# A change to a kernel

A Trainium2 kernel in raw Bass for eight cores. Each change is traced through the code before it is run; then its result is given, and at the end why.

## The inputs

From the reference program:

~~~python
kernel_name = 'mk_sandwich_d1_jaxref_2048_308333'
def setup_inputs(seed: int = 0):
    np.random.seed(seed)
    _w = jnp.asarray
    def _L0_attn_setup():
        import jax, jax.numpy as jnp
        import numpy as np
        B, S, DM = (2, 2048, 2048)
        H, KVH, HD = (16, 4, 128)
        REP = H // KVH
        ROPE_BASE = 10000.0
        EPS = 1e-06
        def _rope_tables(seq_len, dim):
            inv_freq = 1.0 / ROPE_BASE ** (jnp.arange(0, dim, 2, dtype=jnp.float32) / dim)
            t = jnp.arange(seq_len, dtype=jnp.float32)
            freqs = jnp.outer(t, inv_freq)
            emb = jnp.concatenate([freqs, freqs], -1)
            return (jnp.cos(emb), jnp.sin(emb))
        def _rotate_half(x):
            d = x.shape[-1] // 2
            return jnp.concatenate([-x[..., d:], x[..., :d]], axis=-1)
        key = jax.random.key(seed)
        k0, k1, k2, k3, k4 = jax.random.split(key, 5)
        w = lambda k, o, i: jax.random.normal(k, (o, i), jnp.float32) * (1.0 / np.sqrt(i))
        return {'x': jax.random.normal(k0, (B, S, DM), jnp.float32), 'Wq': w(k1, H * HD, DM), 'Wk': w(k2, KVH * HD, DM), 'Wv': w(k3, KVH * HD, DM), 'Wo': w(k4, DM, H * HD)}
    _L0_attn_in = _L0_attn_setup()
    def _L0_ffn_setup():
        import jax, jax.numpy as jnp
        import numpy as np
        EPS = 1e-08
        def _quantize(w):
            gamma = jnp.mean(jnp.abs(w))
            return jnp.clip(jnp.round(w / (gamma + EPS)), -1.0, 1.0)
        def _bitlinear(x, w):
            return jnp.matmul(x, _quantize(w).T)
        key = jax.random.key(seed)
        k1, k2, k3, k4 = jax.random.split(key, 4)
        d, h = (2048, 5632)
        x = jax.random.normal(k1, (4, 2048, d), dtype=jnp.float32)
        w1 = jax.random.normal(k2, (h, d), dtype=jnp.float32)
        w2 = jax.random.normal(k3, (h, d), dtype=jnp.float32)
        w3 = jax.random.normal(k4, (d, h), dtype=jnp.float32)
        return {'x': x, 'w1': w1, 'w2': w2, 'w3': w3}
    _L0_ffn_in = _L0_ffn_setup()
    _d = {
        "L0_attn_x": _L0_attn_in["x"],
        "L0_attn_Wq": _L0_attn_in["Wq"],
        "L0_attn_Wk": _L0_attn_in["Wk"],
        "L0_attn_Wv": _L0_attn_in["Wv"],
        "L0_attn_Wo": _L0_attn_in["Wo"],
        "L0_ffn_w1": _L0_ffn_in["w1"],
        "L0_ffn_w2": _L0_ffn_in["w2"],
        "L0_ffn_w3": _L0_ffn_in["w3"],
    }
    _x0 = _d["L0_attn_x"]
    _d["L0_attn_x"] = jax.random.normal(jax.random.fold_in(jax.random.key(seed), 1), (8, 2048, 2048), dtype=_x0.dtype)
    del _x0
    return _d
~~~

## The kernel

This version passes the check below. Parts that the changes do not touch are left out, as marked.

~~~python
import numpy as np
import ml_dtypes
from contextlib import ExitStack
import concourse.bass as bass
import concourse.mybir as mybir
from concourse.bass_utils import run_bass_kernel_spmd
from concourse.alu_op_type import AluOpType as OP
F32 = mybir.dt.float32
BF16 = mybir.dt.bfloat16
FP8 = mybir.dt.float8e4
AF = mybir.ActivationFunctionType
AXL = mybir.AxisListType
BF = ml_dtypes.bfloat16
S, D, HD = 2048, 2048, 128
NT = 16
HFF = 5632
NHC = HFF // 128
NW = HFF * D
EPS_LN, EPS_ATT, EPS_Q = 1e-5, 1e-6, 1e-8
NU = 80
LAG = 22
NPAIR = 44
ARENA_F32 = 52984
Q0 = 0
XN = 65536
KF = 131072
VT = 147456
RING = 163840
WB = 180224
CS = 188416
TMP = 196608
FIX = 208896
W3Q = 65536
TX = 65536
GATE = 114688
PU = KF + 6144
WS1 = KF
QS1 = VT
HIDO = VT + 8192
QS0 = 188416
WS0 = 196608
EARLY = 196608
W3T = 202752
SB = 204800
# ... lines 45 to 47 left out
OD = 40960
class Pieces:
    def __init__(self):
        self.rows = []
# ... lines 52 to 55 left out
        gam = iter(range(176))
        def put(place, eng, kind, idx):
            n = len(self.rows)
            self.rows.append((eng, kind, idx))
            self.at.setdefault(place, []).append(n)
            tot[eng] += 1
            self.cnt.append(dict(tot))
            if kind != "gam":
                self.cast[(kind, idx)] = tot[eng]
        def gamma(place, engs):
            for e in engs:
                k = next(gam, None)
                if k is not None:
                    put(place, e, "gam", k)
# ... lines 70 to 103 left out
        self.slot, self.use, self.prev = [], [], []
# ... lines 105 to 111 left out
    def of(self, place, eng):
        return [n for n in self.at.get(place, []) if self.rows[n][0] == eng]
PC = Pieces()
NPC = len(PC.rows)
NRA, NRD = PC.cnt[-1]["A"], PC.cnt[-1]["D"]
def q_unit(r):
    if r < 16:
        return r % 4, r // 4
    return 4 + 4 * ((r - 16) // 16) + r % 4, (r // 4) % 4
def upd_count(j):
    return 15 * (j // 16) + min(j % 16 + 1, 15)
PLAIN = [(0, 0), (0, 1), (0, 2), (1, 0), (1, 1), (1, 2), (0, 3), (1, 3)]
ORDER = [(1, 0), (6, 0), (5, 0), (1, 1), (6, 1), (5, 1), (7, 0), (2, 0), (4, 0), (7, 1), (3, 0),
         (2, 1), (4, 1), (3, 1)]
OUTS = [(1, 2), (0, 0), (1, 0), (1, 3), (0, 2), (0, 1), (1, 1), (0, 3)]
BANKS = {1: 0, 2: 0, 6: 1, 7: 1, 5: 2, 3: 2, 4: 3}
NCU = 8 + 14 * (NPAIR - 1)
def strip_of(p):
    return (p // 2) % 2, 2 * (p // 4) + p % 2
def done_u(m, prod, j):
    return 8 + 14 * (m - 1) + ORDER.index((prod, j)) + 1
def end_u(m):
    return 8 + 14 * m
def nth(m, j):
    return 2 * (m - 1) + j + 1
def hid_n(m, k, tb):
    return 8 * ((m - 1) // 2) + OUTS.index((k, tb)) + 1
def sig_n(m, k, tb):
    return 8 * (m // 2 - 1) + OUTS.index((k, tb)) + 1
G3_AT, Q3_AT = {}, {}
_k = 0
for _m in range(1, 19):
    G3_AT[_m] = list(range(_k, min(_k + (2 if _m % 2 else 3), NHC)))
    _k += len(G3_AT[_m])
P_G3 = 19
for _m in range(20, 42):
    Q3_AT[_m] = [2 * (_m - 20), 2 * (_m - 20) + 1]
G3_NTH, _c = {}, {0: 0, 1: 0}
for _m in G3_AT:
    for _k in G3_AT[_m]:
        _c[_m % 2] += 1
        G3_NTH[_k] = (_m % 2, _c[_m % 2])
class Strips:
    def __init__(self):
        self.rows = [("q", p) for p in range(4)]
        for m in range(1, NPAIR):
# ... lines 158 to 161 left out
        self.slot, self.use, self.prev = [], [], []
# ... lines 163 to 171 left out
        self.signs, c = {}, 0
        for row in self.rows:
# ... lines 174 to 176 left out
SC = Strips()
def build_nc():
    nc = bass.Bass("TRN2", target_bir_lowering=False)
    def ext(name, shape, dt=F32):
        return nc.dram_tensor(name, shape, dt, kind="ExternalInput").ap()
# ... lines 182 to 191 left out
    y = nc.dram_tensor("y", [S, D], F32, kind="ExternalOutput").ap()
    x1s = nc.dram_tensor("x1s", [S, D], F32, kind="Internal").ap()
    w3f = nc.dram_tensor("w3f", [NHC, 128, 2048], FP8, kind="Internal").ap()
    hids = nc.dram_tensor("hids", [8, 128, NHC, 256], BF16, kind="Internal").ap()
    with ExitStack() as ctx:
        big = ctx.enter_context(nc.sbuf_tensor("arena", [128, ARENA_F32], F32))
        psa = ctx.enter_context(nc.psum_tensor("psa", [128, 2048], F32))
        psb = ctx.enter_context(nc.psum_tensor("psb", [128, 2048], F32))
        arena = big[:]
        def sem(name):
            return ctx.enter_context(nc.semaphore(name))
        def f32(off, cols):
            return arena[:, off // 4:off // 4 + cols]
        def b16(off, cols):
            return arena[:, off // 4:off // 4 + cols // 2].bitcast(BF16)
        def f8(off, cols):
            return arena[:, off // 4:off // 4 + cols // 4].bitcast(FP8)
        def bank(k, c0=0, n=512):
            t = psa if k < 4 else psb
            return t[:, 512 * (k % 4) + c0:512 * (k % 4) + c0 + n]
        def bank16(k):
            return bank(k).bitcast(BF16)
        def after(eng, s, n):
            if n > 0:
                eng.wait_ge(s, n)
# ... lines 217 to 242 left out
        mv2, lnv2, rstd2 = col[:, 8:10], col[:, 10:11], col[:, 11:12]
        nmr = col[:, 12:13]
        eps_ln, eps_ln4, eps_at = col[:, 13:14], col[:, 14:15], col[:, 15:16]
        gsum = col[:, 16:19]
        thr = col[:, 20:26]
# ... lines 248 to 250 left out
        cring = [f32(RING + 8192 * n, 2048) for n in range(3)] + [f32(EARLY, 2048)]
        qop = [[b16(q + 4096 * k, 2048) for k in range(2)] for q in (QS0, QS1)]
        wsum = [[b16(w + 2048 * k, 1024) for k in range(3)] for w in (WS0, WS1)]
        sb = b16(SB, 2048)
        w3t = f8(W3T, 2048)
# ... lines 256 to 267 left out
        def strip(g, h):
            if g == 3:
                return b16([WB, WB + 4096, KF, KF + 4096][h], 2048)
            return b16(49152 + 4096 * h, 2048)
        def unit_strip(r):
            return strip(None if r < 16 else (r - 16) // 16, r % 4)
        def qchunk(g, i):
            return q_all[:, 4 * g:4 * g + 4, 128 * i:128 * i + 128]
        def hv(ap):
            return ap.rearrange("p (h t) -> p h t", t=128)
# ... lines 278 to 294 left out
        b_r1, b_nm, b_xb, b_x1 = sem("b_r1"), sem("b_nm"), sem("b_xb"), sem("b_x1")
        b_bn2, b_st2, b_ln2, b_r2 = sem("b_bn2"), sem("b_st2"), sem("b_ln2"), sem("b_r2")
# ... lines 297 to 299 left out
        c_sgn, c_q = sem("c_sgn"), sem("c_q")
        c_g3 = [sem("c_g3_dve"), sem("c_g3_act")]
        c_u, c_sig0, c_sig, c_hid = sem("c_u"), sem("c_sig0"), sem("c_sig"), sem("c_hid")
# ... lines 303 to 306 left out
        w_st = sem("w3_st")
# ... lines 308 to 310 left out
        h_first = sem("hid_first")
# ... lines 312 to 315 left out
        BR = [0, 1, 2, 7, 3, 4]
        PB = [1, 2, 0]
        def parts(t):
            return 4 if t == NT - 1 else 1
        ND = [sum(parts(t) for t in range(k)) for k in range(NT + 1)]
        block = ctx.enter_context(nc.Block())
        @block.sync
        def _(sp):
            def load_piece(n):
# ... lines 325 to 342 left out
                else:
                    sp.wait_ge(r_dve, PC.cnt[p]["D"])
                sp.dma_start(out=ring[sl], in_=src).then_inc(r_ld[sl], 16)
            def load_pieces(place):
                for n in PC.at.get(place, []):
                    load_piece(n)
# ... lines 349 to 359 left out
            def load_strip(n):
# ... lines 361 to 370 left out
                        sp.wait_ge(r_dve, NRD)
                    elif SC.slot[n] == 2:
                        sp.wait_ge(b_tr, 32)
                    else:
                        sp.wait_ge(b_u, 8)
                        sp.wait_ge(b_cp, 8)
                elif SC.rows[p][0] == "g":
                    who, c = G3_NTH[SC.rows[p][1]]
                    sp.wait_ge(c_g3[who], c)
                elif SC.rows[p][0] == "w":
                    sp.wait_ge(c_q, SC.signs[SC.rows[p]])
                else:
                    sp.wait_ge(c_sgn, SC.signs[SC.rows[p]])
                sl = SC.slot[n]
                sp.dma_start(out=cring[sl], in_=src).then_inc(s_ld[sl], 16)
            for i in range(NT):
                if i == 9:
                    load_strip(0)
                if i == 13:
                    load_strip(1)
                load_pieces(("b", i))
            for n in range(2, len(SC.rows)):
                load_strip(n)
            def load_x1(t):
                if t < 2:
                    sp.wait_ge(c_u, NCU)
                    sp.wait_ge(x1_st[t], 128)
                else:
                    sp.wait_ge(d_y, ND[t - 1])
                sp.dma_start(out=x1d[t % 2], in_=x1s[128 * t:128 * t + 128, :]).then_inc(x1_ld[t % 2], 16)
            sp.wait_ge(h_st[0], 16 * 20)
            sp.wait_ge(h_st[1], 16 * 20)
            sp.wait_ge(c_sgn, 2 * NHC + NHC)
            sp.wait_ge(c_g3[0], 44 - 18)
            sp.wait_ge(c_g3[1], 18)
            sp.dma_start(out=hbuf[0][:, 0:40], in_=hids[0, :, 0:40]).then_inc(h_first, 16)
            def load_w3(n, lo, hi):
                sp.dma_start(out=w3q[:, lo:hi], in_=w3f[lo:hi].rearrange("h p o -> p h o")).then_inc(w_ld[n], 16)
            sp.wait_ge(w_st, 16 * NHC)
            sp.wait_ge(c_u, done_u(NPAIR - 1, 5, 1))
            load_w3(0, 0, 8)
            load_w3(1, 8, 16)
            sp.wait_ge(c_u, done_u(NPAIR - 1, 4, 1))
            load_w3(2, 16, 24)
            sp.wait_ge(c_u, NCU)
            sp.wait_ge(c_hid, 4 * NHC)
            for n in range(3, 6):
                load_w3(n, 8 * n, min(8 * n + 8, NHC))
# ... lines 419 to 433 left out
        def _(pool):
# ... lines 435 to 442 left out
            for i in range(NT):
                pool.wait_ge(b_x1, i + 1)
                pool.dma_start(out=x1s[128 * i:128 * i + 128, :], in_=ob[i % 2]).then_inc(x1_st[i % 2], 16)
                if i + 2 < NT:
                    pool.dma_start(out=xr[i % 2], in_=x0[128 * (i + 2):128 * (i + 3), :]).then_inc(
                        xr_ld[i % 2], 16)
            def store_hid(m, k):
                hc = 2 * (m // 2) + k
                pool.wait_ge(c_hid, max(hid_n(m, k, tb) for tb in range(4)))
                pool.dma_start(out=hids[:, :, hc, :].rearrange("a p t -> p a t"),
                               in_=hout[k].rearrange("p (a t) -> p a t", t=256)).then_inc(h_st[k], 16)
            def store_w3(k):
                pool.wait_ge(c_q, SC.signs[("w", k)])
                pool.dma_start(out=w3f[k], in_=w3t).then_inc(w_st, 16)
            for m in range(1, NPAIR + 1):
                if m >= 2 and (m - 1) % 2 == 1:
                    store_hid(m - 1, 1)
                    store_hid(m - 1, 0)
                for k in Q3_AT.get(m - 1, [])[1:]:
                    store_w3(k)
                for k in Q3_AT.get(m, [])[:1]:
                    store_w3(k)
            for t in range(NT):
                n = D // parts(t)
                for k in range(parts(t)):
                    pool.wait_ge(d_y, ND[t] + k + 1)
                    pool.dma_start(out=y[128 * t:128 * t + 128, n * k:n * k + n],
                                   in_=od[t % 2][:, n * k:n * k + n]).then_inc(y_st[t % 2], 16)
        @block.tensor
        def _(pe):
            def transposes(src, banks, s, first_wait):
                for half in range(2):
                    first_wait(half)
                    for k in range(8):
                        d = 8 * half + k
                        mm = pe.transpose(bank16(banks[half])[:, 128 * k:128 * k + 128],
                                          src[:, 128 * d:128 * d + 128], ident)
                    mm.then_inc(s, 1)
            def t1(i):
                pe.wait_ge(a_xn, i + 1)
                if i == 0:
                    pe.wait_ge(c_ld, 16)
                def banks_free(half):
                    after(pe, a_xnt, 2 * (i - 2) + half + 1)
                transposes(xnb[i % 2], (4, 5) if i % 2 == 0 else (6, 7), a_tr, banks_free)
            def v_unit(i):
                pe.wait_ge(a_xnt, 2 * i + 2)
                if i == 0:
                    pe.wait_ge(r_act, PC.cast[("wv", 7)])
                after(pe, a_v, i - 1)
                for d in range(16):
                    mm = pe.matmul(bank((i + 1) % 2), xn_all[:, i // 4, d, 128 * (i % 4):128 * (i % 4) + 128],
                                   wvb[:, 512 * d:512 * d + 512], start=(d == 0), stop=(d == 15))
                mm.then_inc(a_pv, 1)
# ... lines 497 to 503 left out
            def unit_mms(r, d0, d1):
                w = unit_strip(r)
                tb = q_unit(r)[1]
                for d in range(d0, d1):
                    mm = pe.matmul(bank(PB[r % 3]), w[:, 128 * d:128 * d + 128], xn_all[:, tb, d],
                                   start=(d == 0), stop=False, skip_group_check=True)
                return mm
            def rot(r):
                pe.wait_ge(a_cs, r + 1)
                pe.matmul(bank(PB[r % 3]), perm, qs, start=False, stop=True,
                          skip_group_check=True).then_inc(a_rot, 1)
            def scores(j):
                g, i = j // 16, j % 16
                pe.wait_ge(a_fin, 16 + 16 * g + 4 * (i // 4) + 4)
                after(pe, t_m, j)
                pe.matmul(bank(3), kf_all[:, g, 128 * i:128 * i + 128], qchunk(g, i),
                          start=True, stop=True).then_inc(t_s, 1)
            def state(j):
                g, i = j // 16, j % 16
                if i == 15:
                    return
                pe.wait_ge(t_ke, j // 4 + 1)
                if j > 0:
                    pe.wait_ge(t_st, upd_count(j - 1))
                kt = ktok[(j // 4) % 2][:, 128 * (i % 4):128 * (i % 4) + 128]
                pe.matmul(bank(6, 0, 128), kt, v_all[:, i, 128 * g:128 * g + 128],
                          start=(i == 0), stop=False, skip_group_check=True)
                pe.matmul(bank(6, 128, 128), kt, ones,
                          start=False, stop=False, skip_group_check=True).then_inc(t_sc, 1)
            def num_den(j):
                g, i = j // 16, j % 16
# ... lines 535 to 548 left out
            def k_tokens(b):
                after(pe, t_ke, b)
                pe.wait_ge(a_fin, 16)
                for k in range(4):
                    i = 4 * (b % 4) + k
                    mm = pe.transpose(bank16(7)[:, 128 * k:128 * k + 128],
                                      kf_all[:, b // 4, 128 * i:128 * i + 128], ident)
                mm.then_inc(t_kt, 1)
# ... lines 557 to 582 left out
            def wo_mm(i, oc, b, u):
                return pe.matmul(bank(BR[u % 6]), q_all[:, oc, 128 * i:128 * i + 128],
                                 wo_t[:, oc, 512 * b:512 * b + 512], start=(oc == 0), stop=(oc == 15))
# ... lines 586 to 611 left out
            def t2(i, banks):
                pe.wait_ge(b_xn, i + 1)
                def banks_free(half):
                    after(pe, b_xnt, 2 * (i - 1) + half + 1)
                transposes(xn2[i % 2], banks, b_tr, banks_free)
# ... lines 617 to 637 left out
            def sum_mm(bk, w):
                pe.wait_ge(g_sum, w + 1)
                pe.matmul(bank(bk, 0, 1), onesf, gsum[:, w:w + 1], start=True, stop=True).then_inc(g_mm, 1)
# ... lines 641 to 661 left out
            def weights(m, prod):
                qa, qb = qop[m % 2]
                s1, s2, s4 = wsum[m % 2]
                return {1: qa[:, 0:1024], 2: qa[:, 1024:2048], 3: s4, 4: qb[:, 1024:2048], 5: s1, 6: s2,
                        7: qb[:, 0:1024]}[prod]
            def tokens(prod, j, d):
                if prod in (4, 5, 6):
                    return tx[{5: 1, 6: 2, 4: 4}[prod]][:, d, 512 * j:512 * j + 512]
                c = 512 * j + (1024 if prod in (3, 7) else 0)
                return q_all[:, d + (8 if prod in (2, 3) else 0), c:c + 512]
# ... lines 672 to 709 left out
            def ffn2_mm(t, b, hc):
                return pe.matmul(bank(4 * (t % 2) + b), hbuf[(t // 2) % 2][:, hc, 128 * (t % 2):128 * (t % 2) + 128],
                                 w3q[:, hc, 512 * b:512 * b + 512], start=(hc == 0), stop=(hc == NHC - 1))
            for t in range(NT):
# ... lines 714 to 730 left out
                if t == 1:
                    pe.wait_ge(c_hid, 4 * NHC)
                for b in range(4):
                    after(pe, d_cp, 4 * (t - 2) + b + 1)
# ... lines 735 to 738 left out
        def _(act):
            def use_pieces(place, lo=0, hi=9):
                for n in PC.of(place, "A")[lo:hi]:
                    _, kind, k = PC.rows[n]
                    act.wait_ge(r_ld[PC.slot[n]], 16 * PC.use[n])
                    src = ring[PC.slot[n]]
                    if kind == "gam":
                        act.activation(src, src, AF.Abs, accum_out=gcol[:, k:k + 1]).then_inc(r_act, 1)
                        continue
                    if kind == "wv":
                        dst = wvb[:, 1024 * k:1024 * k + 1024]
                    elif kind == "wk":
                        dst = strip(None, k // 2)[:, 1024 * (k % 2):1024 * (k % 2) + 1024]
                    elif kind == "wq":
                        g, h = k // 8, (k // 2) % 4
                        if g < 3:
                            act.wait_ge(a_p, 13 + 16 * g + h)
                        elif h < 2:
                            act.wait_ge(a_tr, 32)
                        else:
                            act.wait_ge(t_s, 32)
                        dst = strip(g, h)[:, 1024 * (k % 2):1024 * (k % 2) + 1024]
                    else:
                        act.wait_ge(a_p, 68 + 4 * (k // 8))
                        dst = wo_t[:, k // 2, 1024 * (k % 2):1024 * (k % 2) + 1024]
                    act.copy(dst, src).then_inc(r_act, 1)
            def rstd1(i):
                act.wait_ge(a_stat, i + 1)
                act.activation(lnv[i % 2], mv[i % 2][:, 1:2], AF.Ln, bias=eps_ln).then_inc(a_ln, 1)
                act.wait_ge(a_ln, i + 1)
                act.activation(rstd[i % 2], lnv[i % 2], AF.Exp, scale=-0.5).then_inc(a_rstd, 1)
            def evict1(i):
                for half in range(2):
                    act.wait_ge(a_tr, 2 * i + half + 1)
                    act.copy(xn_all[:, i // 4, 8 * half:8 * half + 8, 128 * (i % 4):128 * (i % 4) + 128],
                             hv(bank16((4 if i % 2 == 0 else 6) + half))).then_inc(a_xnt, 1)
            def copy_v(i):
                act.wait_ge(a_pv, i + 1)
                act.copy(v_all[:, i], bank((i + 1) % 2)).then_inc(a_v, 1)
# ... lines 778 to 791 left out
            def copy_qb(r):
                act.wait_ge(a_p, r + 1)
                after(act, a_cs, r - 1)
                act.copy(qb[r % 2], bank(PB[r % 3])).then_inc(a_qb, 1)
            def exp_r(r):
                act.wait_ge(a_rot, r + 1)
                after(act, a_fin, r)
                act.activation(ex, bank(PB[r % 3]), AF.Exp).then_inc(a_exp, 1)
            def recip(j):
                act.wait_ge(t_nd, j + 1)
                after(act, t_o, j)
                act.activation(rc, bank(5), AF.Ln, bias=eps_at).then_inc(t_ln, 1)
                act.wait_ge(t_ln, j + 1)
                act.activation(rc, rc, AF.Exp, scale=-1.0).then_inc(t_x, 1)
            for r in range(NU + 7):
                if 1 <= r <= NU:
# ... lines 808 to 813 left out
            def copy_o(i, b):
                u = 4 * i + b
                act.wait_ge(b_u, u + 1)
                if b == 0:
                    if i < 2:
                        act.wait_ge(t_s, 64)
                    else:
                        act.wait_ge(x1_st[i % 2], 16 * (i // 2))
                        act.wait_ge(b_xn, i - 1)
                act.copy(ob[i % 2][:, 512 * b:512 * b + 512], bank(BR[u % 6])).then_inc(b_cp, 1)
            def rstd_o(i):
                act.wait_ge(b_st1, i + 1)
                act.activation(lnv[0], mv[0][:, 1:2], AF.Ln, bias=eps_ln).then_inc(b_ln1, 1)
                act.wait_ge(b_ln1, i + 1)
                act.activation(rstd[0], lnv[0], AF.Exp, scale=-0.5).then_inc(b_r1, 1)
            def x_bias(i):
                act.wait_ge(b_nm, i + 1)
                act.wait_ge(xr_ld[i % 2], 16 * (i // 2 + 1))
                act.activation(xr[i % 2], xr[i % 2], AF.Identity, bias=nmr).then_inc(b_xb, 1)
            def rstd_x1(i):
                act.wait_ge(b_st2, i + 1)
                act.activation(lnv2, mv2[:, 1:2], AF.Ln, bias=eps_ln4, scale=4.0).then_inc(b_ln2, 1)
                act.wait_ge(b_ln2, i + 1)
                act.activation(rstd2, lnv2, AF.Exp, scale=-0.5).then_inc(b_r2, 1)
            def evict2(i):
                for half in range(2):
                    act.wait_ge(b_tr, 2 * i + half + 1)
                    act.copy(q_all[:, 8 * half:8 * half + 8, 128 * i:128 * i + 128],
                             hv(bank16(((5, 6) if i < 15 else (3, 7))[half]))).then_inc(b_xnt, 1)
            def signs(row):
                kind, k = row
                n = SC.n[row]
                c = SC.signs[row]
                act.wait_ge(s_ld[SC.slot[n]], 16 * SC.use[n])
                src = cring[SC.slot[n]]
                if kind == "q":
                    m = k // 2
                    w = m % 2
                    if k % 2 == 0 and m < 2:
                        act.wait_ge(g_thr, m + 1)
                    if m == 1:
                        act.wait_ge(b_x1, 15)
                    elif m >= 2:
                        act.wait_ge(c_u, end_u(m - 2))
                    dst = qop[m % 2][k % 2]
                else:
                    w = 2
                    if k == 0:
                        act.wait_ge(g_thr, 3)
                if kind == "q":
                    act.activation(dst, src, AF.Sign, bias=thr[:, 2 * w:2 * w + 1])
                after(act, c_q, c - 1)
                b = 2 * w + (1 if kind == "q" else 0)
                act.activation(sb, src, AF.Sign, bias=thr[:, b:b + 1]).then_inc(c_sgn, 1)
            for b in range(4):
                copy_o(0, b)
            use_pieces(("b", 0))
            for i in range(1, NT + 1):
                rstd_o(i - 1)
                x_bias(i - 1)
                if i >= 2:
                    evict2(i - 2)
                if i in (12, 14, 16):
# ... lines 877 to 885 left out
            def sigmoid0(k, tb):
                act.wait_ge(c_u, PLAIN.index((k, tb)) + 1)
                act.activation(gate[k][tb], bank(4 * k + tb), AF.Sigmoid).then_inc(c_sig0, 1)
            def keep_p1(m, j):
                act.wait_ge(c_u, done_u(m, 1, j))
                if m == 1:
                    act.wait_ge(x1_st[1], 128)
                    act.wait_ge(x1_st[0], 128)
                    act.wait_ge(b_xn, 16)
                elif m % 2 == 0:
                    act.wait_ge(c_hid, hid_n(m - 1, 1, 2 + j))
                else:
                    act.wait_ge(s_u3, nth(m - 1, j))
                act.copy(p1[j], bank(4 * j)).then_inc(s_p1, 1)
            def sigmoid(m, k, tb):
                if m % 2:
                    return
                j = tb % 2
                if (k, tb // 2) == (0, 0):
                    act.wait_ge(c_u, done_u(m, 2, j))
                    act.wait_ge(c_hid, hid_n(m - 1, k, tb))
                    src = bank(4 * j)
                else:
                    made = {(1, 1): s_c22, (1, 0): s_c21, (0, 1): s_c12}[(k, tb // 2)]
                    act.wait_ge(made, nth(m, j))
                    src = gate[k][tb]
                act.activation(gate[k][tb], src, AF.Sigmoid).then_inc(c_sig, 1)
            def abs_sum(k):
                n = SC.n[("g", k)]
                act.wait_ge(s_ld[SC.slot[n]], 16 * SC.use[n])
                src = cring[SC.slot[n]]
                act.activation(src, src, AF.Abs, accum_out=gcol[:, 176 + k:177 + k]).then_inc(c_g3[1], 1)
            sigmoid0(0, 0)
            signs(("q", 3))
# ... lines 920 to 922 left out
            for m in range(1, NPAIR):
# ... lines 924 to 928 left out
                    signs(("q", 2 * m + 2))
                keep_p1(m, 1)
                if m + 1 < NPAIR:
                    signs(("q", 2 * m + 3))
                if w3:
                    signs(("w", w3[0]))
                sigmoid(m, 1, 2)
                sigmoid(m, 0, 0)
                sigmoid(m, 1, 0)
                if w3:
                    signs(("w", w3[1]))
                for k, tb in OUTS[3:7]:
                    sigmoid(m, k, tb)
                if m % 2 == 1:
                    for k in G3_AT.get(m, []):
                        abs_sum(k)
            def copy_d(t, b):
                act.wait_ge(d_u, 4 * t + b + 1)
                if b == 0:
                    after(act, y_st[t % 2], 16 * (t // 2))
                    if t < 2:
                        act.wait_ge(c_u, NCU)
                act.copy(od[t % 2][:, 512 * b:512 * b + 512], bank(4 * (t % 2) + b)).then_inc(d_cp, 1)
            def rstd_d(t):
                act.wait_ge(d_st, t + 1)
                act.activation(lnv[0], mv[0][:, 1:2], AF.Ln, bias=eps_ln).then_inc(d_ln, 1)
                act.wait_ge(d_ln, t + 1)
                act.activation(rstd[0], lnv[0], AF.Exp, scale=-0.5).then_inc(d_r, 1)
            def bias_d(t):
                act.wait_ge(d_nm, t + 1)
                act.wait_ge(x1_ld[t % 2], 16 * (t // 2 + 1))
                n = D // parts(t)
                for c in range(0, D, n):
                    act.activation(x1d[t % 2][:, c:c + n], x1d[t % 2][:, c:c + n], AF.Identity,
                                   bias=nmr).then_inc(d_xb, 1)
            for t in range(NT + 1):
                if t < NT:
# ... lines 966 to 973 left out
        def _(dve):
# ... lines 975 to 979 left out
            def use_pieces(place, lo=0, hi=9):
                for n in PC.of(place, "D")[lo:hi]:
                    k = PC.rows[n][2]
                    dve.wait_ge(r_ld[PC.slot[n]], 16 * PC.use[n])
                    dve.reduce_sum(gcol[:, k:k + 1], ring[PC.slot[n]], axis=AXL.X,
                                   apply_absolute_value=True).then_inc(r_dve, 1)
            def bn(src, st_, b, s):
                return dve.bn_stats(st_[:, 6 * b:6 * b + 6], src[:, 512 * b:512 * b + 512]).then_inc(s, 1)
            def stat1(i):
                dve.wait_ge(x_ld[i % 4], 16 * (i // 4 + 1))
                for b in range(4):
                    bn(xb[i % 4], stats[i % 2], b, a_bn)
                dve.wait_ge(a_bn, 4 * i + 4)
                dve.bn_aggr(mv[i % 2], stats[i % 2]).then_inc(a_stat, 1)
            def norm1(i):
                dve.wait_ge(a_rstd, i + 1)
                after(dve, a_tr, 2 * (i - 1))
                dve.tensor_scalar(xnb[i % 2], xb[i % 4], mv[i % 2][:, 0:1], rstd[i % 2],
                                  OP.subtract, OP.mult).then_inc(a_xn, 1)
# ... lines 999 to 1006 left out
            def cos_sin(r):
                tb = q_unit(r)[1]
                if r == 0:
                    dve.wait_ge(cs_ld, 32)
                dve.wait_ge(a_qb, r + 1)
                dve.tensor_tensor(bank(PB[r % 3]), bank(PB[r % 3]), cos_t[:, 512 * tb:512 * tb + 512], OP.mult)
                after(dve, a_rot, r)
                dve.tensor_tensor(qs, qb[r % 2], sin_t[:, 512 * tb:512 * tb + 512], OP.mult).then_inc(a_cs, 1)
            def clip(r):
                dve.wait_ge(a_exp, r + 1)
                dve.tensor_scalar(ex, ex, 1.0, None, OP.min).then_inc(a_min, 1)
            def elu1(r):
                sidx, tb = q_unit(r)
                if r == 48:
                    dve.wait_ge(r_act, PC.cnt[PC.last_wide]["A"])
                dst = (kf_all[:, sidx] if sidx < 4 else q_all[:, sidx - 4])[:, 512 * tb:512 * tb + 512]
                dve.wait_ge(a_min, r + 1)
                dve.scalar_tensor_tensor(dst, bank(PB[r % 3]), 1.0, ex, OP.add, OP.max).then_inc(a_fin, 1)
            def masked(j):
                dve.wait_ge(t_s, j + 1)
                after(dve, t_nd, j - 1)
                dve.tensor_tensor(hv(sm[j % 2]), hv(bank(3)),
                                  mask[:, None, :].to_broadcast([128, 4, 128]), OP.mult).then_inc(t_m, 1)
            def state_copy(j):
                if j % 16 == 15:
                    return
                dve.wait_ge(t_sc, upd_count(j))
                after(dve, t_nd, j)
                dve.tensor_copy(st[j % 2], bank(6, 0, 256)).then_inc(t_st, 1)
            def attn_out(j):
                dve.wait_ge(t_x, j + 1)
                dve.tensor_tensor(qchunk(j // 16, j % 16), hv(bank(4)), hv(rc), OP.mult).then_inc(t_o, 1)
            def k_tokens(b):
                dve.wait_ge(t_kt, b + 1)
                after(dve, t_sc, upd_count(4 * b - 5) if b >= 2 else 0)
                dve.tensor_copy(ktok[b % 2], bank16(7)[:, 0:512]).then_inc(t_ke, 1)
# ... lines 1043 to 1060 left out
            def stat_o(i, b):
                dve.wait_ge(b_cp, 4 * i + b + 1)
                bn(ob[i % 2], stats[0], b, b_bn)
            def aggr_o(i):
                dve.wait_ge(b_bn, 4 * i + 4)
                dve.bn_aggr(mv[0], stats[0]).then_inc(b_st1, 1)
            def neg_mean(i):
                dve.wait_ge(b_r1, i + 1)
                dve.tensor_scalar(nmr, mv[0][:, 0:1], rstd[0], -1.0, OP.mult, OP.mult).then_inc(b_nm, 1)
            def x1_tile(i):
                dve.wait_ge(b_xb, i + 1)
                dve.scalar_tensor_tensor(ob[i % 2], ob[i % 2], rstd[0], xr[i % 2],
                                         OP.mult, OP.add).then_inc(b_x1, 1)
                dve.wait_ge(b_x1, i + 1)
                for b in range(4):
                    bn(ob[i % 2], stats[1], b, b_bn2)
                dve.wait_ge(b_bn2, 4 * i + 4)
                dve.bn_aggr(mv2, stats[1]).then_inc(b_st2, 1)
            def threshold(w, bk, n):
                dve.wait_ge(g_mm, n)
                dve.tensor_scalar(thr[:, 2 * w:2 * w + 1], bank(bk, 0, 1), 0.5 / NW, 0.5 * EPS_Q,
                                  OP.mult, OP.add)
                dve.tensor_scalar(thr[:, 2 * w + 1:2 * w + 2], bank(bk, 0, 1), -0.5 / NW, -0.5 * EPS_Q,
                                  OP.mult, OP.add).then_inc(g_thr, 1)
            def norm2(i):
                dve.wait_ge(b_r2, i + 1)
                if i >= 2:
                    dve.wait_ge(b_tr, 2 * (i - 1))
                else:
                    dve.wait_ge(a_p, NU)
                dve.tensor_scalar(xnb[i % 2], ob[i % 2], mv2[:, 0:1], rstd2,
                                  OP.subtract, OP.mult).then_inc(b_xn, 1)
            def add_plain(k):
                dve.wait_ge(c_sgn, k + 1)
                dve.tensor_tensor(qop[0][k], qop[0][k], sb, OP.add).then_inc(c_q, 1)
            for b in range(3):
                stat_o(0, b)
            use_pieces(("b", 0))
            for i in range(1, NT + 1):
                if i == 12:
                    threshold(0, 5, 1)
                stat_o(i - 1, 3)
                aggr_o(i - 1)
                neg_mean(i - 1)
# ... lines 1105 to 1118 left out
                if i == 15:
                    dve.wait_ge(r_act, NRA)
                    dve.wait_ge(r_dve, NRD)
                    dve.reduce_sum(gsum[:, 1:2], gcol[:, 88:176], axis=AXL.X).then_inc(g_sum, 1)
                if i == 9:
                    last = max(n for n in range(NPC) if PC.rows[n][1:] == ("gam", 87))
                    dve.wait_ge(r_act, PC.cnt[last]["A"])
                    dve.wait_ge(r_dve, PC.cnt[last]["D"])
                    dve.reduce_sum(gsum[:, 0:1], gcol[:, 0:88], axis=AXL.X).then_inc(g_sum, 1)
            def add_signs(row):
                dve.wait_ge(c_sgn, SC.signs[row])
                dst = qop[(row[1] // 2) % 2][row[1] % 2]
                dve.tensor_tensor(dst, dst, sb, OP.add).then_inc(c_q, 1)
            def ternary(row):
                dve.wait_ge(c_sgn, SC.signs[row])
                after(dve, w_st, 16 * row[1])
                dve.scalar_tensor_tensor(w3t, cring[SC.slot[SC.n[row]]], thr[:, 4:5], sb,
                                         OP.is_gt, OP.min, saturate=False).then_inc(c_q, 1)
            def s12(m):
                qa, qb = qop[m % 2]
                s1, s2, _ = wsum[m % 2]
                dve.wait_ge(c_q, SC.signs[("q", 2 * m + 1)])
                if m == 1:
                    dve.wait_ge(x1_st[0], 128)
                dve.tensor_tensor(s1, qb[:, 0:1024], qb[:, 1024:2048], OP.add).then_inc(w_s1, 1)
                dve.wait_ge(w_s1, m)
                dve.tensor_tensor(s2, s1, qa[:, 0:1024], OP.subtract).then_inc(w_s2, 1)
            def s34(m):
                qa, qb = qop[m % 2]
                _, s2, s4 = wsum[m % 2]
                dve.tensor_tensor(qb[:, 0:1024], qa[:, 0:1024], qb[:, 0:1024], OP.subtract).then_inc(c_w, 1)
                dve.wait_ge(w_s2, m)
                dve.tensor_tensor(s4, qa[:, 1024:2048], s2, OP.subtract).then_inc(c_w, 1)
            def t124(j):
                def quarter(k, n):
                    return q_all[:, 8 * k:8 * k + 8, 1024 * n + 512 * j:1024 * n + 512 * j + 512]
                def block(k):
                    return tx[k][:, :, 512 * j:512 * j + 512]
                if j == 0:
                    dve.wait_ge(b_u, 64)
                dve.wait_ge(b_xnt, 24 + 8 * j)
                dve.tensor_tensor(block(1), quarter(0, 1), quarter(0, 0), OP.subtract).then_inc(s_t, 1)
                dve.wait_ge(s_t, 3 * j + 1)
                dve.tensor_tensor(block(2), quarter(1, 1), block(1), OP.subtract).then_inc(s_t, 1)
                dve.wait_ge(s_t, 3 * j + 2)
                dve.tensor_tensor(block(4), block(2), quarter(1, 0), OP.subtract).then_inc(s_t, 1)
            def t3(j):
                dve.wait_ge(s_t, 6)
                dve.wait_ge(c_u, (6, 8)[j])
                c = 1024 + 512 * j
                dve.tensor_tensor(q_all[:, 0:8, c:c + 512], q_all[:, 8:16, c:c + 512], q_all[:, 0:8, c:c + 512],
                                  OP.subtract).then_inc(s_t, 1)
            def sum_u2(m, j):
                dve.wait_ge(c_u, done_u(m, 6, j))
                dve.wait_ge(s_p1, nth(m, j))
                if m % 2 == 0:
                    dve.wait_ge(c_hid, hid_n(m - 1, 0, 2 + j))
                elif m > 1:
                    dve.wait_ge(s_c12, nth(m - 1, j))
                dve.tensor_tensor(u2[j], bank(4 * j + 1), p1[j], OP.add).then_inc(s_u2, 1)
            def sum_u3(m, j):
                dve.wait_ge(c_u, done_u(m, 7, j))
                last = m if j else m - 1
                if last % 2:
                    dve.wait_ge(c_hid, hid_n(last, 1, 1 - j))
                elif last:
                    dve.wait_ge(s_c21, nth(last, 1 - j))
                dve.tensor_tensor(u3, bank(4 * j + 1), p1[j], OP.add).then_inc(s_u3, 1)
            def out22(m, j):
                dve.wait_ge(s_u3, nth(m, j))
                dst = p1[j] if m % 2 else gate[1][2 + j]
                if m % 2 == 0:
                    dve.wait_ge(c_hid, hid_n(m - 1, 1, 2 + j))
                dve.tensor_tensor(dst, bank(4 * j + 2), u3, OP.add).then_inc(s_c22, 1)
            def out21(m, j):
                dve.wait_ge(c_u, done_u(m, 4, j))
                dst = u3 if m % 2 else gate[1][j]
                if m % 2:
                    dve.wait_ge(s_c22, nth(m, j))
                else:
                    dve.wait_ge(c_hid, hid_n(m - 1, 1, j))
                dve.tensor_tensor(dst, u3, bank(4 * j + 3), OP.subtract).then_inc(s_c21, 1)
            def out12(m, j):
                dve.wait_ge(c_u, done_u(m, 3, j))
                dst = u2[j] if m % 2 else gate[0][2 + j]
                dve.wait_ge(s_u2, nth(m, j))
                if m % 2 == 0:
                    dve.wait_ge(c_hid, hid_n(m - 1, 0, 2 + j))
                dve.tensor_tensor(dst, bank(4 * j + 2), u2[j], OP.add).then_inc(s_c12, 1)
            def hidden(m, k, tb):
                if m % 2 == 0:
                    return
                j = tb % 2
                if (k, tb // 2) == (0, 0):
                    dve.wait_ge(c_u, done_u(m, 2, j))
                    src = bank(4 * j)
                else:
                    made, src = {(1, 1): (s_c22, p1[j]), (1, 0): (s_c21, u3), (0, 1): (s_c12, u2[j])}[(k, tb // 2)]
                    dve.wait_ge(made, nth(m, j))
                if m == 1:
                    dve.wait_ge(c_sig0, 8)
                else:
                    dve.wait_ge(c_sig, sig_n(m - 1, k, tb))
                    dve.wait_ge(h_st[k], 16 * (m // 2))
                dve.tensor_tensor(hout[k][:, 512 * tb:512 * tb + 512], src, gate[k][tb], OP.mult).then_inc(c_hid, 1)
            def abs_sum(m, n0, n1):
                if m % 2:
                    return
                for k in G3_AT.get(m, [])[n0:n1]:
                    n = SC.n[("g", k)]
                    dve.wait_ge(s_ld[SC.slot[n]], 16 * SC.use[n])
                    dve.reduce_sum(gcol[:, 176 + k:177 + k], cring[SC.slot[n]], axis=AXL.X,
                                   apply_absolute_value=True).then_inc(c_g3[0], 1)
            t124(0)
            add_signs(("q", 2))
            add_signs(("q", 3))
            s12(1)
            s34(1)
            t124(1)
            t3(0)
            t3(1)
            for m in range(1, NPAIR + 1):
                if m >= 2:
                    out12(m - 1, 1)
                    hidden(m - 1, 0, 3)
                if m == NPAIR:
                    break
                sum_u2(m, 0)
                for k in Q3_AT.get(m - 1, [])[1:]:
                    ternary(("w", k))
                if m + 1 < NPAIR:
                    add_signs(("q", 2 * m + 2))
                sum_u2(m, 1)
                if m + 1 < NPAIR:
                    add_signs(("q", 2 * m + 3))
                    s12(m + 1)
                sum_u3(m, 0)
                out22(m, 0)
                if m + 1 < NPAIR:
                    s34(m + 1)
                hidden(m, 1, 2)
                hidden(m, 0, 0)
                out21(m, 0)
                abs_sum(m, 0, 1)
# ... lines 1263 to 1265 left out
                for k in Q3_AT.get(m, [])[:1]:
                    ternary(("w", k))
                hidden(m, 1, 3)
                out12(m, 0)
                hidden(m, 0, 2)
                hidden(m, 0, 1)
                out21(m, 1)
                hidden(m, 1, 1)
                abs_sum(m, 1, 3)
                if m == P_G3 - 1:
                    dve.wait_ge(c_g3[0], 26)
                    dve.wait_ge(c_g3[1], 18)
                    dve.reduce_sum(gsum[:, 2:3], gcol[:, 176:220], axis=AXL.X).then_inc(g_sum, 1)
                if m == P_G3 - 1:
                    threshold(2, 3, 3)
            def stat_d(t, b):
                dve.wait_ge(d_cp, 4 * t + b + 1)
                bn(od[t % 2], stats[0], b, d_bn)
            def finish(t):
                dve.wait_ge(d_bn, 4 * t + 4)
                dve.bn_aggr(mv[0], stats[0]).then_inc(d_st, 1)
                dve.wait_ge(d_r, t + 1)
                dve.tensor_scalar(nmr, mv[0][:, 0:1], rstd[0], -1.0, OP.mult, OP.mult).then_inc(d_nm, 1)
                n = D // parts(t)
                for k in range(parts(t)):
                    dve.wait_ge(d_xb, ND[t] + k + 1)
                    dve.scalar_tensor_tensor(od[t % 2][:, n * k:n * k + n], od[t % 2][:, n * k:n * k + n],
                                             rstd[0], x1d[t % 2][:, n * k:n * k + n],
                                             OP.mult, OP.add).then_inc(d_y, 1)
            for t in range(NT):
                for b in range(4):
                    stat_d(t, b)
                finish(t)
    return nc
def _host_pack(Wq, Wk, Wv, Wo, w1, w2, w3):
    f = lambda a: np.asarray(a, np.float32)
    wqkT = np.concatenate([f(Wk), f(Wq)], 0)
# ... lines 1303 to 1327 left out
def kernel(L0_attn_x, L0_attn_Wq, L0_attn_Wk, L0_attn_Wv, L0_attn_Wo,
           L0_ffn_w1, L0_ffn_w2, L0_ffn_w3):
    x = np.ascontiguousarray(np.asarray(L0_attn_x, np.float32))
    wqk, wvp, wop, w1p, w2p, w3p = _host_pack(L0_attn_Wq, L0_attn_Wk, L0_attn_Wv, L0_attn_Wo,
                                              L0_ffn_w1, L0_ffn_w2, L0_ffn_w3)
    cos, sin, cst = _tables()
    nc = build_nc()
    shared = dict(wqk=wqk, wv=wvp, wo=wop, w1s=w1p, w2s=w2p, w3s=w3p, cosd=cos, sind=sin, cst=cst)
    in_maps = [dict(x0=np.ascontiguousarray(x[c]), **shared) for c in range(8)]
    res = run_bass_kernel_spmd(nc, in_maps, core_ids=list(range(8)))
    return np.stack([np.asarray(r["y"], np.float32) for r in res.results], 0)
~~~

## The check

Each version is built for the chip and then run in the instruction-level simulator with its race detector on. The run must end, and the outputs must be finite and agree with the reference within bounds. A version can fail by a data race, a semaphore race, a deadlock, NaN or inf, wrong values, a read of memory that it has not written, or a refusal by the build. The simulator fills memory that was never written with NaN and refuses most reads of bytes that still belong to an earlier tile.

## Change 1, to the kernel above

~~~diff
--- before.py
+++ after.py
@@ -144,8 +144,10 @@
     G3_AT[_m] = list(range(_k, min(_k + (2 if _m % 2 else 3), NHC)))
     _k += len(G3_AT[_m])
 P_G3 = 19
+_k = 0
 for _m in range(20, 42):
-    Q3_AT[_m] = [2 * (_m - 20), 2 * (_m - 20) + 1]
+    Q3_AT[_m] = list(range(_k, _k + (1 if _m % 2 else 3)))
+    _k += len(Q3_AT[_m])
 G3_NTH, _c = {}, {0: 0, 1: 0}
 for _m in G3_AT:
     for _k in G3_AT[_m]:
@@ -377,10 +379,8 @@
                 elif SC.rows[p][0] == "g":
                     who, c = G3_NTH[SC.rows[p][1]]
                     sp.wait_ge(c_g3[who], c)
-                elif SC.rows[p][0] == "w":
+                else:
                     sp.wait_ge(c_q, SC.signs[SC.rows[p]])
-                else:
-                    sp.wait_ge(c_sgn, SC.signs[SC.rows[p]])
                 sl = SC.slot[n]
                 sp.dma_start(out=cring[sl], in_=src).then_inc(s_ld[sl], 16)
             for i in range(NT):
@@ -458,9 +458,9 @@
                 if m >= 2 and (m - 1) % 2 == 1:
                     store_hid(m - 1, 1)
                     store_hid(m - 1, 0)
-                for k in Q3_AT.get(m - 1, [])[1:]:
+                for k in Q3_AT.get(m - 1, [])[2:]:
                     store_w3(k)
-                for k in Q3_AT.get(m, [])[:1]:
+                for k in Q3_AT.get(m, [])[:2]:
                     store_w3(k)
             for t in range(NT):
                 n = D // parts(t)
@@ -832,7 +832,7 @@
                 act.activation(xr[i % 2], xr[i % 2], AF.Identity, bias=nmr).then_inc(b_xb, 1)
             def rstd_x1(i):
                 act.wait_ge(b_st2, i + 1)
-                act.activation(lnv2, mv2[:, 1:2], AF.Ln, bias=eps_ln4, scale=4.0).then_inc(b_ln2, 1)
+                act.activation(lnv2, mv2[:, 1:2], AF.Ln, bias=eps_ln).then_inc(b_ln2, 1)
                 act.wait_ge(b_ln2, i + 1)
                 act.activation(rstd2, lnv2, AF.Exp, scale=-0.5).then_inc(b_r2, 1)
             def evict2(i):
@@ -851,20 +851,12 @@
                     w = m % 2
                     if k % 2 == 0 and m < 2:
                         act.wait_ge(g_thr, m + 1)
-                    if m == 1:
-                        act.wait_ge(b_x1, 15)
-                    elif m >= 2:
-                        act.wait_ge(c_u, end_u(m - 2))
-                    dst = qop[m % 2][k % 2]
                 else:
                     w = 2
                     if k == 0:
                         act.wait_ge(g_thr, 3)
-                if kind == "q":
-                    act.activation(dst, src, AF.Sign, bias=thr[:, 2 * w:2 * w + 1])
                 after(act, c_q, c - 1)
-                b = 2 * w + (1 if kind == "q" else 0)
-                act.activation(sb, src, AF.Sign, bias=thr[:, b:b + 1]).then_inc(c_sgn, 1)
+                act.activation(sb, src, AF.Sign, bias=thr[:, 2 * w:2 * w + 1]).then_inc(c_sgn, 1)
             for b in range(4):
                 copy_o(0, b)
             use_pieces(("b", 0))
@@ -935,10 +927,12 @@
                 sigmoid(m, 1, 2)
                 sigmoid(m, 0, 0)
                 sigmoid(m, 1, 0)
-                if w3:
+                if w3[1:]:
                     signs(("w", w3[1]))
                 for k, tb in OUTS[3:7]:
                     sigmoid(m, k, tb)
+                if w3[2:]:
+                    signs(("w", w3[2]))
                 if m % 2 == 1:
                     for k in G3_AT.get(m, []):
                         abs_sum(k)
@@ -1092,7 +1086,7 @@
                                   OP.subtract, OP.mult).then_inc(b_xn, 1)
             def add_plain(k):
                 dve.wait_ge(c_sgn, k + 1)
-                dve.tensor_tensor(qop[0][k], qop[0][k], sb, OP.add).then_inc(c_q, 1)
+                dve.scalar_tensor_tensor(qop[0][k], cring[3], thr[:, 0:1], sb, OP.is_gt, OP.min).then_inc(c_q, 1)
             for b in range(3):
                 stat_o(0, b)
             use_pieces(("b", 0))
@@ -1125,15 +1119,22 @@
                     dve.wait_ge(r_act, PC.cnt[last]["A"])
                     dve.wait_ge(r_dve, PC.cnt[last]["D"])
                     dve.reduce_sum(gsum[:, 0:1], gcol[:, 0:88], axis=AXL.X).then_inc(g_sum, 1)
-            def add_signs(row):
+            def ternary(row):
+                kind, k = row
+                n = SC.n[row]
                 dve.wait_ge(c_sgn, SC.signs[row])
-                dst = qop[(row[1] // 2) % 2][row[1] % 2]
-                dve.tensor_tensor(dst, dst, sb, OP.add).then_inc(c_q, 1)
-            def ternary(row):
-                dve.wait_ge(c_sgn, SC.signs[row])
-                after(dve, w_st, 16 * row[1])
-                dve.scalar_tensor_tensor(w3t, cring[SC.slot[SC.n[row]]], thr[:, 4:5], sb,
-                                         OP.is_gt, OP.min, saturate=False).then_inc(c_q, 1)
+                if kind == "w":
+                    w, dst = 2, w3t
+                    after(dve, w_st, 16 * k)
+                else:
+                    m = k // 2
+                    w, dst = m % 2, qop[m % 2][k % 2]
+                    if m == 1:
+                        dve.wait_ge(b_x1, 15)
+                    elif m >= 2:
+                        dve.wait_ge(c_u, end_u(m - 2))
+                dve.scalar_tensor_tensor(dst, cring[SC.slot[n]], thr[:, 2 * w:2 * w + 1], sb, OP.is_gt, OP.min,
+                                         saturate=False if kind == "w" else None).then_inc(c_q, 1)
             def s12(m):
                 qa, qb = qop[m % 2]
                 s1, s2, _ = wsum[m % 2]
@@ -1230,8 +1231,8 @@
                     dve.reduce_sum(gcol[:, 176 + k:177 + k], cring[SC.slot[n]], axis=AXL.X,
                                    apply_absolute_value=True).then_inc(c_g3[0], 1)
             t124(0)
-            add_signs(("q", 2))
-            add_signs(("q", 3))
+            ternary(("q", 2))
+            ternary(("q", 3))
             s12(1)
             s34(1)
             t124(1)
@@ -1244,13 +1245,13 @@
                 if m == NPAIR:
                     break
                 sum_u2(m, 0)
-                for k in Q3_AT.get(m - 1, [])[1:]:
+                for k in Q3_AT.get(m - 1, [])[2:]:
                     ternary(("w", k))
                 if m + 1 < NPAIR:
-                    add_signs(("q", 2 * m + 2))
+                    ternary(("q", 2 * m + 2))
                 sum_u2(m, 1)
                 if m + 1 < NPAIR:
-                    add_signs(("q", 2 * m + 3))
+                    ternary(("q", 2 * m + 3))
                     s12(m + 1)
                 sum_u3(m, 0)
                 out22(m, 0)
@@ -1272,6 +1273,8 @@
                 out21(m, 1)
                 hidden(m, 1, 1)
                 abs_sum(m, 1, 3)
+                for k in Q3_AT.get(m, [])[1:2]:
+                    ternary(("w", k))
                 if m == P_G3 - 1:
                     dve.wait_ge(c_g3[0], 26)
                     dve.wait_ge(c_g3[1], 18)
~~~

### Trace

1. The diff, in order.
- `Q3_AT` for m = 20..41: three w rows at even m, one at odd m, instead of two each.
- `load_strip`: a slot whose previous row is q now waits on `c_q`, not `c_sgn`.
- Pool: the `store_w3` split moves from `[1:]`/`[:1]` to `[2:]`/`[:2]`.
- `rstd_x1`: `eps_ln4, scale=4.0` becomes `eps_ln`.
- `signs`: the Sign into `qop` and its waits `b_x1` 15 and `end_u(m-2)` are removed; one Sign into `sb` stays, biased by `thr[2w]`.
- Act main loop: w3[1] and w3[2] placed separately.
- `add_plain`: now reads `cring[3]`, `thr[:, 0:1]` and `sb`, and writes `qop[0][k]`.
- `ternary` replaces `add_signs` and serves q and w; its q form reads `cring` on DVE and takes over the removed waits.
- DVE loop: calls renamed, and w3[1] is made at the end of the iteration.

2. Are the values still right? Let t = `thr[2w]`, positive. `sb` = Sign(x + t). `is_gt` then `min` gives: x > t, min(1, 1) = 1; between, min(0, 1) = 0; x < -t, min(0, -1) = -1. The old sum of two Signs gave 2, 0, -2, and Ln of 4·var halved the normalised tokens in return. Weights of half the size with tokens of twice the size give the same product. The value of `eps_ln` is set in a part left out, but `rstd1` uses that column with an unscaled variance. The scaling agrees.

3. Row counts. Even m give 11·3 = 33, odd m 11·1 = 11, so 44 rows, k = 0..43. m = 20: [0, 1, 2]; m = 21: [3]; m = 22: [4, 5, 6]; m = 41: [43]. `16 * NHC` for `w_st` and 132 signs still hold. The body of `Strips.__init__` is partly left out, so its row order is not seen; the consumers' own order is checked next.

4. Can three rows deadlock on `sb` or `w3t`? At m = 20 Act signs q42, q43, w0, w1, w2. DVE makes q42, q43, w0 in mid-iteration, w1 at the end, and w2 after `sum_u2(21, 0)`. Same order. Act's sign of w2 waits for w1's `c_q`, and DVE reaches w1 after `out21(20, 1)`, whose Act inputs (the sigmoids) precede that sign in Act's program. DVE's w1 waits `w_st` 16, and Pool stores w0 and w1 in step 20, w2 in step 21. At odd m, `[1:2]` and `[2:]` are empty. No cycle.

5. The removed waits on `qop`. Act no longer writes it. DVE's `ternary(("q", 2m+2))` writes `qop[(m+1) % 2]` and waits `end_u(m - 1)`; at m = 1 that is 8, at m = 42 it is 8 + 14·41 = 582. `sum_u2(m, 0)` just before already waits for `done_u(m, 6, 0)`, which is larger, so PE has finished with the operand. For m = 1 the wait `b_x1` 15 moved along. `s12` waits for `c_q` before reading the results, which covers the same-engine read after write that the Trainium skill says needs a semaphore on VectorE.

6. `add_plain` on `cring[3]`. EARLY covers 196608..204800, over `wsum[0]` (196608..202752) and `w3t` (202752..204800). `wsum[0]` is first written by `s12(2)`, later on DVE than both `add_plain` calls; `w3t` later still. The reuse of slot 3 by strip 1 is gated by the new `c_q` wait. The slot numbers of rows 0 and 1, and where `add_plain` sits in the loop, are left out, so whether SP's wait at i = 13 is met in time is not judged.

7. The new DVE reads of `cring` for q rows need every later writer of those bytes to wait. Strip reloads do, through `c_q`. Who writes there after the last strip? SP, directly after the `load_strip` loop, waits `h_st` 320 twice, `c_sgn` 132, `c_g3[0]` 26 and `c_g3[1]` 18, then issues `dma_start(out=hbuf[0][:, 0:40], ...)`.

8. Where is `hbuf[0]`? Its definition is left out, but the printed sizes narrow it. One buffer is 44·256·2 = 22528 bytes; two are 45056; RING 163840 + 45056 = 208896, exactly FIX. `w3q` fills 65536..155648 and `hout` 155648..163840. The waits `c_sgn` and `c_g3` name the readers of `cring`, which would be pointless unless the buffer lies over it. Chunks 0..39 are then 163840..184320, over slots 0 and 1 fully and the first half of slot 2 (180224..188416). Whichever ring slot holds the last strip, the DMA writes part of it.

9. Is the last q read ordered before that DMA? The last q rows are q86 and q87 at m = 42. Act's sign of q87 waits `c_q` 131, so `c_sgn` 132 proves that q86's ternary and all w rows are done. It proves only that Act has read q87's strip. DVE's `ternary(("q", 87))` itself waits for `c_sgn` 132 and then reads `cring[SC.slot[n]]`. SP is released by the same value.

10. Could another SP wait cover it? `h_st` 320 is 20 stores per k, the last for m = 39. `c_g3` ended at m = 18. The final strip load needed `c_q` only of an earlier row in its slot, never of q87. No SP wait demands `c_q` 132. Before the change the add for q87 read `qop` and `sb` only, so `c_sgn` 132 was the full release; w43's ternary was covered by `c_q` 131. Now a DVE read of the strip and a DMA write to the same bytes hang on one semaphore value with nothing between them.

11. Weighing. The arithmetic, the w schedule and the `qop` waits hold. The uncovered access is the read of the q87 strip against the first `hbuf[0]` load, unordered on every schedule, whatever the timing. A data race is forecast. The remaining doubt is the unseen address of `hbuf`, which the byte sums support strongly, and the unseen place of `add_plain`.

Verdict before the run: it fails with a data race (chance of passing: 6 in 100).

### Result

The version failed with a data race.

~~~text
RaceCondition: Single-core race (core 0)
READ(arena) without proper synchronization with prior op WRITE(arena) that updates hid_first to 16, but this READ only waited on hid_first >= 0. The prior op is SDMA packets on HWDGE queue of SP (qSPDynamicHW) engines 0,1,2,3,4,5,6,7,8,9,10,11,12,13,14,15 (#435 on engine 0).
Prior Instruction I-918 :  SP DMACopy out=[dt.bfloat16@arena_set+81920:[[105968, 128], [1, 10240]]] in=[dt.bfloat16@hids_set:[[11264, 128], [1, 10240]]] queue=qSPDynamicHW mode=Copy oob_is_err=True cce_op=AluOpType.bypass single_packet=False ant_dge_precooked=True  update:S[hid_first]+=16
Current Instruction I-22144 : DVE TensorScalarPtr out=[dt.bfloat16@arena_set+75776:[[105968, 128], [1, 2048]]] in=[dt.float32@arena_set+45056:[[52984, 128], [1, 2048]], dt.float32@arena_set+52898:[[52984, 128], [1, 1]], dt.bfloat16@arena_set+102400:[[105968, 128], [1, 2048]]] op0=AluOpType.is_gt reverse0=False op1=AluOpType.min reverse1=False apply_transpose=False is_tensor_scalar_addr=False is_scalar_tensor_tensor=True is_tensor_tensor_scan=False negate_second_output=False  update:S[c_q]++1
~~~

## Trying a fix

Step 9 found this. The write I-918 covers arena bytes 163840..184320; I-22144, the q87 ternary (out at byte 151552, `qop[1][1]`), reads slot 2 from byte 180224. SP needs `c_q` 132, which counts that read; `c_sgn` 132 counts only Act's.

~~~diff
--- before.py
+++ after.py
@@ -402,4 +402,5 @@
             sp.wait_ge(h_st[1], 16 * 20)
             sp.wait_ge(c_sgn, 2 * NHC + NHC)
+            sp.wait_ge(c_q, 2 * NHC + NHC)
             sp.wait_ge(c_g3[0], 44 - 18)
             sp.wait_ge(c_g3[1], 18)
~~~

DVE raises `c_q` once per row, 88 q and 44 w, so 132 arrives only with the completed q87 ternary, the last DVE read of a strip. That ternary needs `c_sgn` 132 and `end_u(41)`, neither of which depends on the `hbuf[0]` load, so no cycle appears. Later SP loads already need products made from q87. The left-out `hbuf[1]` loads and a final value error that the race hid remain as small risks. Chance of passing: 93 in 100.

The patched version passed the check.

The passing run confirms that SP's missing wait was the fault and that the added one leaves no deadlock; a chip was not tried. It cures: the `hbuf[0]` load now follows the last ternary's completion. The whole change stays; only a possible overlap of that load with the ternary goes. The `c_sgn` wait beside it is now redundant, because `ternary` itself waits for that count.

## Why change 1 failed

The rule comes from the code: the first `hbuf[0]` load may start only when every reader of the strip bytes beneath it has finished. Before the change `add_signs` read only `qop` and `sb`, so Act's last Sign marked the last strip read. A chip would be exposed too: the Trainium skill's overview says that engines run in parallel and synchronise only through semaphores.

The trace in hindsight. The forecast was right. Steps 9 and 10 decided it.

One reason in step 4 is false: it names the sigmoids as the Act inputs of `out21(20, 1)`. At even m the dependence runs the other way: `sigmoid(20, 1, 1)` waits for `s_c21` from that call, and the call's own Act input is `p1` from `keep_p1`, through `u3`. `keep_p1` too precedes the sign of w2 in Act's program, and `out21(20, 1)` precedes w1 in DVE's, so the conclusion that there is no cycle stands.

Step 8 inferred the left-out `hbuf` address; the message's destination confirms its start. Step 6 left the slots of rows 0 and 1 and `add_plain`'s place open, and step 2 the value of `eps_ln`; the patched version, which adds only the SP wait, settles those for the check.

To carry over. When a change makes a second engine read a staged buffer after the engine that used to read it last, check every wait that releases those bytes, including a later DMA into another buffer laid over them, and not only the ring's own reload wait.
